# A change to a kernel

A Trainium2 kernel in raw Bass. Each change is traced through the code before it is run; then its result is given, and at the end why.

## The inputs

From the reference program:

~~~python
kernel_name = 'mk_adj_preln_d2_adj_r2_7ee320'
~~~

The reference program's inputs, by name, type and shape:

~~~text
x: float32 [8192, 128]
adj: float32 [8192, 8192]
L0_gnn_W: float32 [128, 128]
L0_gnn_b: float32 [128]
L1_gnn_gcn_w: float32 [128, 128]
L1_gnn_gcn_b: float32 [128]
L1_gnn_ln_g: float32 [128]
L1_gnn_ln_b: float32 [128]
L1_gnn_w_in: float32 [128, 512]
L1_gnn_conv_w: float32 [256, 4]
L1_gnn_conv_b: float32 [256]
L1_gnn_w_xp: float32 [256, 40]
L1_gnn_w_dt: float32 [8, 256]
L1_gnn_b_dt: float32 [256]
L1_gnn_A_log: float32 [256, 16]
L1_gnn_D_skip: float32 [256]
L1_gnn_w_out: float32 [256, 128]
~~~

## The kernel

This version passes the check below. Parts that the changes do not touch are left out, as marked.

~~~python
import itertools
from contextlib import ExitStack
import concourse.bass as bass
from concourse import mybir
P = 128
N = 8192
F = 128
DI = 256
DS = 16
RANK = 8
HALVES = DI // P
STRIP = 1024
NS = N // STRIP
TPS = STRIP // P
BJ = 256
JT = BJ // P
NB = N // BJ
BPS = STRIP // BJ
BLOCK = JT * STRIP
MM = 512
RING = 7
RING_A = RING + 1
RING_C = 4
T = 512
NCH = N // T
ARENA = 25 * STRIP + T + 8
CPS = STRIP // T
CT = T // P
NBC = 2 * DS
RANKS = NBC
LOW = 2 * NBC
KP = LOW + NBC
KD = KP + RANK
CONV = 4
LN_EPS = 1e-5
DEG_EPS = 1e-9
HSB = 12
AHEAD = 12
KEPT = 1
DEGREE = 1
GCN, BIAS, STATS, AGGREGATE, NORMALISE = -26, -25, -23, -19, -18
TRANSPOSE, XZ, SILU, DBC, SPLIT = -14, (-13, -11, -9, -8), -8, -7, -6
DT, SOFTPLUS, WEIGHTED_U = -5, -4, -3
QSUM, NSUM = (11, 11, 10, 8), 6
LOAD_X1, SKIP, GATE, OUT, RESIDUAL, STORE = 22, 21, 22, 30, 32, 33
PJ = 2 * JT
S1B = 3
CSB = 3
SPARED = 3
SLOT_US = 4.2
F32 = mybir.dt.float32
F32R = mybir.dt.float32r
ALU = mybir.AluOpType
ACT = mybir.ActivationFunctionType
def pass_a_order(i):
    lower, upper = list(range(BPS * i)), list(range(BPS * (i + 1), NB))
    total, products = len(lower) + len(upper), len(lower)
    return [(lower if (n + 1) * products // total > n * products // total else upper).pop(0) for n in range(total)]
def chunk_at(g, stage):
    k, n = divmod(g - stage, DS)
    return k if n == 0 and 0 <= k < NCH else None
def build(nc, adj, x, w0t, b0, gcn_w, gcn_b, ln_g, ln_b, w_in, conv_rows, conv_b, w_x, w_dt, b_dt, a_log, d_skip,
          w_out, ident_in, out):
    x1_dram = nc.dram_tensor("x1_scratch", (P, N // P * F), F32, kind="Internal").ap()
    lower0_dram = nc.dram_tensor("lower0_scratch", (P, N), F32, kind="Internal").ap()
    c_dram = nc.dram_tensor("c_scratch", (NCH, DS * T), F32, kind="Internal").ap()
    upper1_dram = nc.dram_tensor("upper1_scratch", (P, N), F32, kind="Internal").ap()
    loads = [("A", i, s) for i in range(NS) for s in pass_a_order(i)]
    loads += [("B", i, s) for i in reversed(range(NS)) for s in reversed(range(BPS * (i + 1), NB))]
    pairs_of = {k: list(range((k // CPS + 1) * BPS // 2)) for k in range(NCH)}
    for k in (2, 3):
        pairs_of[k] = pairs_of[k][BPS // 2:] + pairs_of[k][:BPS // 2]
    loads += [("C", k, p) for k, n in ((2, BPS // 2), (3, 1)) for p in pairs_of[k][:n]]
    loads += [("C", k, p) for k in (0, 1) for p in pairs_of[k]]
    loads += [("C", k, p) for k, n in ((2, BPS // 2), (3, 1)) for p in pairs_of[k][n:]]
    loads += [("C", k, p) for k in range(4, NCH) for p in pairs_of[k]]
    load_at = {key: q for q, key in enumerate(loads)}
    slot_of, turn_of, last_in_slot = [], [], []
    for phase, _, _ in loads:
# ... lines 80 to 98 left out
    for q, (phase, i, _) in enumerate(loads):
# ... lines 100 to 105 left out
    FIRST_SLOT, LAST_SLOT = GCN, DS * (NCH - 1) + STORE + 1
# ... lines 107 to 112 left out
    QUADS = DS // 4
    def small_us(g):
        us = 0.25
        for stage, cost in ((GCN, 1.2), (TRANSPOSE, 0.5), (XZ[0], 3.7), (XZ[1], 3.7), (XZ[2], 1.1), (XZ[3], 1.1),
                            (DBC, 2.0), (DT, 0.3), (DT + 1, 0.3), (OUT, 2.3)):
            us += cost if chunk_at(g, stage) is not None else 0
        return us + 1.75 * sum(chunk_at(g, DS // QUADS * n + QSUM[n]) is not None for n in range(QUADS))
# ... lines 120 to 148 left out
    misc_at = {key: m for m, key in enumerate(misc)}
    with ExitStack() as ctx:
        def sb(name, shape, dt=F32):
            return ctx.enter_context(nc.sbuf_tensor(name, shape, dt))
        def sem(name):
            return ctx.enter_context(nc.semaphore(name))
# ... lines 155 to 165 left out
        def work(cols):
            top[0] += cols
            assert top[0] <= ARENA
            return arena[:, top[0] - cols:top[0]]
# ... lines 170 to 179 left out
        top[0] = 0
        def work2(*dims):
            size = 1
            for d in dims:
                size *= d
            v = work(size)
            if len(dims) == 2:
                v = v.rearrange("p (a b) -> p a b", a=dims[0])
            return v
        s1 = [work2(T) for _ in range(S1B)]
        gbuf = work2(CT, F)
        h_t = work2(CONV + T)
        cv = work2(HALVES, T)
        u = [work2(HALVES, T) for _ in range(2)]
        sz = [work2(HALVES, T) for _ in range(2)]
        bcv = work2(T)
        dt = [work2(HALVES, T) for _ in range(2)]
        w = [work2(HALVES, T) for _ in range(2)]
        da = [work2(HALVES, T) for _ in range(3)]
        hs_pairs = [work2(2 * HALVES * T) for _ in range(HSB // 2 - RING + RING_C)]
        hs_pairs += [ring[:, r, :] for r in range(RING_C, RING)]
        hs = [hs_pairs[b // 2][:, b % 2 * HALVES * T:(b % 2 + 1) * HALVES * T].rearrange("p (a b) -> p a b", a=HALVES)
              for b in range(HSB)]
        csb = [work2(2, T) for _ in range(CSB)]
        yg = work2(HALVES, T)
        x1t = work2(CT, F)
        parts = [sb(f"parts{i}", [KD, T], F32R) for i in range(2)]
        ident = sb("ident", [P, P])
        pick = sb("pick", [KP, NBC], F32R)
        ones = sb("ones", [P, 1])
        w0t_sb = sb("w0t_sb", [P, F])
        b0_sb = sb("b0_sb", [P, F])
        gw_sb = sb("gw_sb", [P, F])
        gb_sb = sb("gb_sb", [P, F])
        ln_sb = sb("ln_sb", [P, 2])
        w_in_sb = sb("w_in_sb", [P, 2 * DI])
        w_conv = sb("w_conv", [P, CONV, DI])
        cols_sb = sb("cols_sb", [P, 3, HALVES])
        wx_sb = sb("wx_sb", [P, HALVES, KD])
        wdt_sb = sb("wdt_sb", [P, DI])
        wdt_parts = sb("wdt_parts", [KD, DI], F32R)
        a_sb = sb("a_sb", [P, HALVES, DS])
        wo_sb = sb("wo_sb", [P, HALVES, F])
# ... lines 223 to 230 left out
        ps = ctx.enter_context(nc.psum_tensor("ps", [P, 8, MM], F32))
# ... lines 232 to 277 left out
        pieces_done = sem("pieces_done")
        s1_ready = sem("s1_ready")
        misc_full = sem("misc_full")
        misc_free = sem("misc_free")
        relu_done = sem("relu_done")
        stats_done = sem("stats_done")
        halo_done = sem("halo_done")
        w_conv_ready = sem("w_conv_ready")
        u_ready = sem("u_ready")
        sz_ready = sem("sz_ready")
        bc_high = sem("bc_high")
        c_copied = sem("c_copied")
        dt_ready = sem("dt_ready")
        w_ready = sem("w_ready")
        b_ready = sem("b_ready")
        c_out = sem("c_out")
        c_in = [sem(f"c_in{i}") for i in range(CSB)]
        da_ready = sem("da_ready")
        dbu_done = sem("dbu_done")
        scan_done = sem("scan_done")
        state_saved = sem("state_saved")
        mult_done = sem("mult_done")
        pair_done = sem("pair_done")
        quad_in = sem("quad_in")
        quad_done = sem("quad_done")
        nsum_done = sem("nsum_done")
        y_free = sem("y_free")
        yg_ready = sem("yg_ready")
        x1t_in = sem("x1t_in")
        out_done = sem("out_done")
        NORM_C = 2 * NS
        block = ctx.enter_context(nc.Block())
        def tile_of(h, t):
            return h[:, t * F:(t + 1) * F]
        def rows(v, n):
            return v.rearrange("p (t f) -> p t f", t=n)
        def halves(v):
            return v.rearrange("p (h c) -> p h c", c=MM)
        def piece_of(blk, a):
            return blk.rearrange("p (c a m) -> p a c m", c=CPS, a=JT)[:, a]
        def slot_block(slot):
            return ring[:, slot, :] if slot < RING else eighth
        def misc_of(kind, k):
            return misc_ps
        def evacuated(eng, kind, k):
            eng.wait_ge(misc_free, misc_at[kind, k] + 1)
        QUAD_CHUNKS = NCH - SPARED
        def sums(k, n):
            if k < QUAD_CHUNKS:
                return QUADS * k + n // 4 + 1
            return QUADS * QUAD_CHUNKS + DS // 2 * (k - QUAD_CHUNKS) + n // 2 + 1
        weight_loads = [
            (ident[:, :], ident_in), (w0t_sb[:, :], w0t), (b0_sb[:, :], b0.to_broadcast([P, F])),
            (gw_sb[:, :], gcn_w), (gb_sb[:, :], gcn_b.to_broadcast([P, F])),
            (ln_sb[:, 0:1], ln_g), (ln_sb[:, 1:2], ln_b), (w_in_sb[:, :], w_in),
            (w_conv[:, :, :], conv_rows.to_broadcast([P, CONV * DI]).rearrange("p (k d) -> p k d", k=CONV)), (cols_sb[:, 0, :], conv_b), (cols_sb[:, 1, :], b_dt),
# ... lines 334 to 340 left out
        def _(sp):
            def load(q):
                _, i, s = loads[q]
                old = last_in_slot[q]
                if old is not None:
                    if old in adds_at:
                        sp.wait_ge(adds_done, adds_at[old])
                    if old in blocks_at:
                        sp.wait_ge(blocks_done, blocks_at[old])
                    if old in pieces_at:
                        sp.wait_ge(lo_ready, pieces_at[old])
                    sp.wait_ge(ring_in[slot_of[q]], 16 * (turn_of[q] - 1))
                if loads[q][0] == "C":
                    strip, c = divmod(i, CPS)
                    rows_in = adj[2 * s:2 * s + 2, strip, :, c * JT * T:(c + 1) * JT * T]
                    sp.dma_start(slot_block(slot_of[q]).rearrange("p (s a) -> p s a", s=2),
                                 rows_in.rearrange("s p a -> p s a")).then_inc(ring_in[slot_of[q]], 16)
                else:
                    sp.dma_start(slot_block(slot_of[q]), adj[s, i]).then_inc(ring_in[slot_of[q]], 16)
            for i in range(NS):
                for s in pass_a_order(i):
                    load(load_at["A", i, s])
                for b in range(BPS):
                    if i:
                        sp.wait_ge(adds_done, adds_per_strip * i)
                        sp.wait_ge(diag_done, i)
                        sp.wait_ge(diag_in[b], 16 * i)
                    sp.dma_start(diag[:, b, :], adj[BPS * i + b, i]).then_inc(diag_in[b], 16)
            first_c = load_at["C", 2, pairs_of[2][0]]
            for q in range(load_at["B", NS - 2, NB - 1], first_c):
                load(q)
            q = first_c
            for g in slots:
                pair = (g + 4) // 2
                if g % 2 == 0 and 0 <= pair < NCH * DS // 2:
                    k, n = divmod(2 * pair, DS)
                    if pair == 0:
                        sp.wait_ge(s1_ready, 2)
                    sp.wait_ge(c_out, 16 * (k + 1))
                    if pair >= CSB:
                        sp.wait_ge(mult_done, 2 * (pair - CSB) + 2)
                        sp.wait_ge(c_in[pair % CSB], 16 * (pair // CSB))
                    sp.dma_start(csb[pair % CSB], c_dram[k:k + 1, n * T:(n + 2) * T].rearrange("a (n t) -> a n t", n=2)
                                 .to_broadcast([P, 2, T])).then_inc(c_in[pair % CSB], 16)
                while q < len(loads) and block_end.get(last_in_slot[q], g) <= g:
                    load(q)
                    q += 1
            assert q == len(loads)
        @block.gpsimd
        def _(pool):
            nc.gpsimd.memset(wdt_sb[:, :], 0.0).then_inc(cleared, 1)
            nc.gpsimd.memset(wx_sb[:, :, RANKS:LOW], 0.0).then_inc(cleared, 1)
            nc.gpsimd.memset(ones[:, :], 1.0).then_inc(consts_done, 1)
            nc.gpsimd.memset(minus_half[:, :], -0.5).then_inc(consts_done, 1)
            nc.gpsimd.memset(state[:, :, :], 0.0).then_inc(consts_done, 1)
            pool_steps = itertools.count(1)
            def norm_scale(m, cols):
                pool.wait_ge(base_ready, m + 1)
                if m == 0:
                    pool.wait_ge(consts_done, 3)
                else:
                    pool.wait_ge(norm_ready, m)
                nc.gpsimd.tensor_scalar(nmr[:, 0:cols], mv[:, 0:cols, 0], -1.0, None, ALU.mult)
                nc.gpsimd.tensor_scalar(base[:, 0:cols], mv[:, 0:cols, 1], LN_EPS, None, ALU.add)\
                    .then_inc(pool_step, 1)
                pool.wait_ge(pool_step, next(pool_steps))
                nc.gpsimd.tensor_tensor(rstd[:, 0:cols], base[:, 0:cols], minus_half[:, 0:cols], ALU.pow)\
                    .then_inc(pow_done, 1)
                pool.wait_ge(pow_done, m + 1)
                nc.gpsimd.tensor_tensor(nmr[:, 0:cols], nmr[:, 0:cols], rstd[:, 0:cols], ALU.mult)\
                    .then_inc(norm_ready, 1)
            def degree_scale(m):
                pool.wait_ge(base_ready, m + 1)
                pool.wait_ge(consts_done, 3)
                pool.wait_ge(norm_ready, m)
                nc.gpsimd.tensor_tensor(rstd[:, :], base[:, :], minus_half[:, :], ALU.pow).then_inc(pow_done, 1)
            for i in range(NS):
                norm_scale(2 * i, TPS)
                degree_scale(2 * i + 1)
            for n in range(NS):
                norm_scale(2 * NS + n, TPS)
            for g in range(FIRST_SLOT, LAST_SLOT):
                k = chunk_at(g, AGGREGATE)
                if k is not None:
                    norm_scale(3 * NS + k, CT)
                k = chunk_at(g, WEIGHTED_U)
                if k:
                    if k >= 2:
                        pool.wait_ge(dbu_done, DS * (k - 1))
                    pool.wait_ge(dt_ready, k + 1)
                    pool.wait_ge(u_ready, k + 1)
                    nc.gpsimd.tensor_tensor(w[k % 2], dt[k % 2], u[k % 2], ALU.mult).then_inc(w_ready, 1)
                k = chunk_at(g, GATE)
                if k is not None:
                    pool.wait_ge(y_free, HALVES * (k + 1))
                    pool.wait_ge(sz_ready, k + 1)
                    nc.gpsimd.tensor_tensor(yg, yg, sz[k % 2], ALU.mult).then_inc(yg_ready, 1)
                if 0 <= g < NCH * DS:
                    buf = hs[g % HSB]
                    pool.wait_ge(state_saved, g + 1)
                    pool.wait_ge(c_in[g // 2 % CSB], 16 * (g // (2 * CSB) + 1))
                    c_row = csb[g // 2 % CSB][:, g % 2:g % 2 + 1, :].to_broadcast([P, HALVES, T])
                    nc.gpsimd.tensor_tensor(buf, buf, c_row, ALU.mult).then_inc(mult_done, 1)
                    k, n = divmod(g, DS)
                    if k < QUAD_CHUNKS and n % 4 == 2 and n >= 6:
                        q = g // 4 - 1
                        pool.wait_ge(quad_in, 16 * (q - k + 1))
                        first, second = (hs[(4 * q + j) % HSB] for j in range(2))
                        nc.gpsimd.tensor_tensor(first, first, second, ALU.add).then_inc(quad_done, 1)
                    if k < QUAD_CHUNKS and n % 4 == 3 and n < DS - 4:
                        pool.wait_ge(mult_done, g + 1)
                        pool.dma_start(hs_pairs[(g // 2 - 1) % (HSB // 2)], hs_pairs[g // 2 % (HSB // 2)],
                                       accum_op=ALU.add).then_inc(quad_in, 16)
                    if k < QUAD_CHUNKS and n % 2 and n >= DS - 4:
                        pool.wait_ge(mult_done, g + 1)
                        even = hs[(g - 1) % HSB]
                        nc.gpsimd.tensor_tensor(even, even, buf, ALU.add).then_inc(pair_done, 1)
                        if n == DS - 1:
                            pool.wait_ge(pair_done, 2 * (k + 1))
                            first = hs[(g - 3) % HSB]
                            nc.gpsimd.tensor_tensor(first, first, even, ALU.add).then_inc(quad_done, 1)
        @block.vector
        def _(dve):
            steps = [0]
            def step(ins):
                steps[0] += 1
                ins.then_inc(dve_step, 1)
                dve.wait_ge(dve_step, steps[0])
            powers = [0]
            def tile_stats(tiles, first=0):
                for t, v in enumerate(tiles, first):
                    ins = nc.vector.bn_stats(stats[:, t, :], v)
                return ins
            def norm_stats(tiles, taken=0):
                n = len(tiles)
                step(tile_stats(tiles[taken:], taken))
                aggregate(n)
            def aggregate(n):
                if powers[0]:
                    dve.wait_ge(norm_ready, powers[0])
                for t in range(n):
                    ins = nc.vector.bn_aggr(mv[:, t, :], stats[:, t, :])
                ins.then_inc(base_ready, 1)
                powers[0] += 1
# ... lines 485 to 498 left out
            def degree_base(i):
                dve.wait_ge(fold_done, i + 1)
                dve.wait_ge(normed, i + 1)
                powers[0] += 1
                nc.vector.tensor_scalar(base[:, :], ps_deg, DEG_EPS, None, ALU.add).then_inc(base_ready, 1)
            def scale_h0(i):
                dve.wait_ge(pow_done, powers[0])
                deg = dcol[:, i * TPS:(i + 1) * TPS]
                nc.vector.tensor_copy(deg, rstd[:, :]).then_inc(norm_ready, 1)
                dve.wait_ge(norm_ready, powers[0])
                hv = rows(h0[:, i * STRIP:(i + 1) * STRIP], TPS)
                nc.vector.tensor_tensor(hv, hv, deg.unsqueeze(2).to_broadcast([P, TPS, F]),
                                        ALU.mult).then_inc(h0_ready, 1)
            total_adds = 0
            for i in range(NS):
                order = [("ring", load_at["A", i, s]) for s in pass_a_order(i)] + [("diag", b) for b in range(BPS)]
                def arrived(where):
                    kind, q = where
                    if kind == "ring":
                        dve.wait_ge(ring_in[slot_of[q]], 16 * turn_of[q])
                        return slot_block(slot_of[q])
                    dve.wait_ge(diag_in[q], 16 * (i + 1))
                    return diag[:, q, :]
# ... lines 522 to 525 left out
                total_adds += 1
                nc.vector.tensor_tensor(acc, first, second, ALU.add).then_inc(adds_done, 1)
                for n, where in enumerate(order[2:]):
                    if n == DEGREE and i:
# ... lines 530 to 532 left out
                    if n == 4:
                        if i == 1:
                            constants()
                        if i == 2:
                            dve.wait_ge(wdt_placed, 16)
                            nc.vector.tensor_copy(wdt_parts[:, :], wdt_sb[0:KD, :]).then_inc(wdt_ready, 1)
                        dve.wait_ge(xs_in[i % 2], 16 * (i // 2 + 1))
                        if i:
# ... lines 541 to 544 left out
                    total_adds += 1
                    nc.vector.tensor_tensor(acc, acc, v, ALU.add).then_inc(adds_done, 1)
                dve.wait_ge(adds_done, total_adds)
                nc.vector.tensor_tensor(piece_of(acc, 0), piece_of(acc, 0), piece_of(acc, 1), ALU.add).then_inc(rows_summed, 1)
            degree_base(NS - 1)
            scale_h0(NS - 1)
# ... lines 551 to 607 left out
            for g in range(FIRST_SLOT, LAST_SLOT):
                for k in range(NCH):
# ... lines 610 to 613 left out
                    if k < CPS:
                        dve.wait_ge(l1_staged, NS - 1)
                        nc.vector.tensor_tensor(s1[k % S1B], sums_in, l1_stage[:, k * T:(k + 1) * T], ALU.add)\
                            .then_inc(s1_ready, 1)
                    elif k < CPS * (NS - 1):
                        dve.wait_ge(l1_back[k % S1B], 16 * ((k - CPS) // S1B + 1))
                        nc.vector.tensor_tensor(s1[k % S1B], sums_in, s1[k % S1B], ALU.add).then_inc(s1_ready, 1)
                    else:
                        dve.wait_ge(misc_full, misc_at["gcn", k - S1B] + 1)
                        nc.vector.tensor_copy(s1[k % S1B], sums_in).then_inc(s1_ready, 1)
                if 0 <= g < NCH * DS:
                    k, n = divmod(g, DS)
                    if n == 0:
                        dve.wait_ge(w_ready, k + 1)
                    dve.wait_ge(b_ready, g + 1)
                    if g:
                        dve.wait_ge(scan_done, 2 * g - 1)
                    nc.vector.tensor_tensor(dbu_ps[g % 2], w[k % 2],
                                            b_ps[g % 2].unsqueeze(1).to_broadcast([P, HALVES, T]), ALU.mult)\
                        .then_inc(dbu_done, 1)
                k = chunk_at(g, BIAS)
                if k is not None:
                    dve.wait_ge(misc_full, misc_at["gcn", k] + 1)
                    if k:
                        dve.wait_ge(misc_full, misc_at["tr", k - 1] + 1)
                    nc.vector.tensor_tensor(gbuf, rows(misc_of("gcn", k), CT),
                                            gb_sb[:, :].unsqueeze(1).to_broadcast([P, CT, F]), ALU.add)\
                        .then_inc(misc_free, 1)
                for t in range(CT):
# ... lines 643 to 648 left out
                        if t == CT - 1:
                            ins.then_inc(stats_done, 1)
                k = chunk_at(g, AGGREGATE)
                if k is not None:
                    dve.wait_ge(stats_done, k + 1)
                    aggregate(CT)
                for h in range(HALVES):
                    k = chunk_at(g, SKIP + h)
                    if k is None:
                        continue
                    if h == 0:
                        dve.wait_ge(nsum_done, sums(k, DS - 1))
                        if k:
                            dve.wait_ge(misc_full, misc_at["out", k - 1] + 1)
                    nc.vector.scalar_tensor_tensor(yg[:, h, :], u[k % 2][:, h, :], cols_sb[:, 2, h:h + 1],
                                                   y_ps[:, h, :], ALU.mult, ALU.add).then_inc(y_free, 1)
                k = chunk_at(g, RESIDUAL)
                if k is not None:
                    dve.wait_ge(misc_full, misc_at["out", k] + 1)
                    dve.wait_ge(x1t_in, 16 * (k + 1))
                    nc.vector.tensor_tensor(x1t, rows(misc_of("out", k), CT), x1t, ALU.add)\
                        .then_inc(misc_free, 1)
                if 0 <= g < NCH * DS:
                    k, n = divmod(g, DS)
                    dve.wait_ge(da_ready, g + 1)
                    if k:
                        dve.wait_ge(state_saved, g - DS + 1)
                    if g >= HSB:
                        k_old, n_old = divmod(g - HSB, DS)
                        if k_old < QUAD_CHUNKS and n_old % 4:
                            dve.wait_ge(quad_done, (g - HSB) // 4 + 1)
                        else:
                            dve.wait_ge(nsum_done, sums(k_old, n_old))
                    dve.wait_ge(dbu_done, g + 1)
                    for h in range(HALVES):
                        nc.vector.tensor_tensor_scan(hs[g % HSB][:, h, :], da[g % 3][:, h, :], dbu_ps[g % 2][:, h, :],
                                                     state[:, h, n:n + 1], ALU.mult, ALU.add).then_inc(scan_done, 1)
                k = chunk_at(g, SPLIT)
                if k is not None:
                    dve.wait_ge(bc_high, k + 1)
                    low = parts[k % 2][LOW:KD, :]
                    nc.vector.tensor_tensor(low, misc_of("dbc", k)[LOW:KD, :], low.bitcast(F32), ALU.subtract)\
                        .then_inc(misc_free, 1)
                if chunk_at(g, WEIGHTED_U) == 0:
                    dve.wait_ge(dt_ready, 1)
                    nc.vector.tensor_tensor(w[0], dt[0], u[0], ALU.mult).then_inc(w_ready, 1)
        @block.tensor
        def _(pe):
            def arrived(q):
                pe.wait_ge(ring_in[slot_of[q]], 16 * turn_of[q])
                return slot_block(slot_of[q])
            def product(acc, h, s, blk, start, stop):
                for a in range(JT):
                    for c in range(STRIP // MM):
                        last = nc.tensor.matmul(acc[:, c, :], tile_of(h, JT * s + a),
                                                blk[:, (c * JT + a) * MM:(c * JT + a + 1) * MM],
                                                start=start and a == 0, stop=stop and a == JT - 1)
                return last
            pe.wait_ge(consts_done, 3)
            def diagonal(i):
                pe.wait_ge(h0_ready, i + 1)
                for b in range(BPS):
                    pe.wait_ge(diag_in[b], 16 * (i + 1))
                    last = product(acc0[i % 2], h0, BPS * i + b, diag[:, b, :], i == 0 and b == 0, b == BPS - 1)
                last.then_inc(diag_done, 1)
            def fold(i):
                pe.wait_ge(rows_summed, i + 1)
                if i:
                    pe.wait_ge(h0_ready, i)
                for t in range(TPS):
                    col = t // CT * JT * MM + t % CT * P
                    last = nc.tensor.matmul(ps_deg[:, t:t + 1], rowacc[i % 2][:, col:col + P], ones[:, :],
                                            start=True, stop=True)
                last.then_inc(fold_done, 1)
# ... lines 723 to 738 left out
            def through_w(n, i):
                if n == 0:
                    pe.wait_ge(part_ready, NS)
                    src = l0_sums[i % 2]
                else:
                    pe.wait_ge(s0_ready, n)
                    pe.wait_ge(x1_ready, n)
                    src = s0
                for t in range(TPS):
                    last = nc.tensor.matmul(ps_w[:, t // CT, t % CT * F:(t % CT + 1) * F],
                                            src[:, t * P:(t + 1) * P], w0t_sb[:, :], start=True, stop=True)
                last.then_inc(w_done, 1)
# ... lines 751 to 762 left out
            def split_product(acc, r, a, layer, start, stop):
                buf, blk = r % 2, r // JT
                for adj_part, h_part in ((0, 0), (0, 1), (1, 0)):
                    if adj_part:
                        pe.wait_ge(lo_ready, r + 1)
                    for c in range(STRIP // MM):
                        last = nc.tensor.matmul(
                            acc[:, c, :], h_parts[:, blk % 2, layer, h_part, a * F:(a + 1) * F],
                            adj_parts[:, buf, adj_part, c * MM:(c + 1) * MM],
                            start=start and (adj_part, h_part) == (0, 0), stop=stop and adj_part == 1)
                return last
# ... lines 774 to 792 left out
            def c_products(mms):
                for k, p, j in mms:
# ... lines 795 to 797 left out
                    if first and j == 0:
                        if k <= 3:
                            pe.wait_ge(normed, NORM_C - k // 2)
                        else:
                            pe.wait_ge(s1_ready, k - 1)
                    last = nc.tensor.matmul(acc_c[k % 2] if k >= 2 else y_ps[:, k, :], tile_of(h1, PJ * p + j),
                                            blk[:, j * T:(j + 1) * T],
# ... lines 805 to 807 left out
            def use_misc(key):
                if misc_at[key]:
                    pe.wait_ge(misc_free, misc_at[key])
                return misc_ps
            c_products(products[FIRST_SLOT - 1])
            for g in range(FIRST_SLOT, LAST_SLOT):
# ... lines 814 to 821 left out
                for n in range(QUADS):
                    k = chunk_at(g, 4 * n + QSUM[n])
                    if k is not None and k < QUAD_CHUNKS:
                        pe.wait_ge(quad_done, QUADS * k + n + 1)
                        if n == 0 and k:
                            pe.wait_ge(y_free, HALVES * k)
                        for h in range(HALVES):
                            last = nc.tensor.matmul(y_ps[:, h, :], ident[:, :], hs[(DS * k + 4 * n) % HSB][:, h, :],
                                                    start=n == 0, stop=n == QUADS - 1)
                        last.then_inc(nsum_done, 1)
                G, odd = divmod(g - NSUM, 2)
                if not odd and QUAD_CHUNKS * DS // 2 <= G < NCH * DS // 2:
                    pair = G % (DS // 2)
                    pe.wait_ge(mult_done, 2 * G + 2)
                    if pair == 0:
                        pe.wait_ge(y_free, HALVES * (G // (DS // 2)))
                    for j in range(2):
                        for h in range(HALVES):
                            last = nc.tensor.matmul(y_ps[:, h, :], ident[:, :], hs[(2 * G + j) % HSB][:, h, :],
                                                    start=pair == 0 and j == 0,
                                                    stop=pair == DS // 2 - 1 and j == 1)
                    last.then_inc(nsum_done, 1)
                k = chunk_at(g, GCN)
                if k is not None:
                    pe.wait_ge(s1_ready, k + 1)
                    m_ps = use_misc(("gcn", k))
                    for t in range(CT):
                        last = nc.tensor.matmul(m_ps[:, t * F:(t + 1) * F], s1[k % S1B][:, t * P:(t + 1) * P],
                                                gw_sb[:, :], start=True, stop=True)
                    last.then_inc(misc_full, 1)
                k = chunk_at(g, OUT)
                if k is not None:
                    pe.wait_ge(yg_ready, k + 1)
                    m_ps = use_misc(("out", k))
                    for t in range(CT):
                        for h in range(HALVES):
                            last = nc.tensor.matmul(m_ps[:, t * F:(t + 1) * F], yg[:, h, t * P:(t + 1) * P],
                                                    wo_sb[:, h, :], start=h == 0, stop=h == HALVES - 1)
                    last.then_inc(misc_full, 1)
                k = chunk_at(g, TRANSPOSE)
                if k is not None:
                    pe.wait_ge(normed, NORM_C + k + 1)
                    m_ps = use_misc(("tr", k))
                    for t in range(CT):
                        last = nc.tensor.transpose(m_ps[:, t * P:(t + 1) * P], gbuf[:, t, :], ident[:, :])
                    last.then_inc(misc_full, 1)
                for c in range(2 * HALVES):
                    k = chunk_at(g, XZ[c])
                    if k is not None:
                        evacuated(pe, "tr", k)
                        m_ps = use_misc((f"xz{c}", k))
                        if c < HALVES:
                            pe.wait_ge(halo_done, k + 1)
                            pe.wait_ge(w_conv_ready, 1)
                            for tap in range(CONV):
                                last = nc.tensor.matmul(m_ps, w_conv[:, tap, c * P:(c + 1) * P],
                                                        h_t[:, 1 + tap:1 + tap + T],
                                                        start=tap == 0, stop=tap == CONV - 1)
                        else:
                            last = nc.tensor.matmul(m_ps, w_in_sb[:, c * P:(c + 1) * P], h_t[:, CONV:CONV + T],
                                                    start=True, stop=True)
                        last.then_inc(misc_full, 1)
                k = chunk_at(g, DBC)
                if k is not None:
                    pe.wait_ge(u_ready, k + 1)
                    m_ps = use_misc(("dbc", k))
                    for h in range(HALVES):
                        last = nc.tensor.matmul(m_ps[0:KD, :], wx_sb[:, h, :], u[k % 2][:, h, :],
                                                start=h == 0, stop=h == HALVES - 1)
                    last.then_inc(misc_full, 1)
                for h in range(HALVES):
                    k = chunk_at(g, DT + h)
                    if k is not None:
                        pe.wait_ge(wdt_ready, 1)
                        evacuated(pe, "dbc", k)
                        pe.wait_ge(c_copied, k + 1)
                        m_ps = use_misc((f"dt{h}", k))
                        nc.tensor.matmul(m_ps, wdt_parts[:, h * P:(h + 1) * P], parts[k % 2][:, :],
                                         start=True, stop=True).then_inc(misc_full, 1)
                c_products(products[g])
        @block.scalar
        def _(act):
            def load_xs(n, i):
                act.dma_start(xs[n % 2], x[:, i * STRIP:(i + 1) * STRIP]).then_inc(xs_in[n % 2], 16)
# ... lines 906 to 910 left out
            def normalise(src, dst, n, func):
                for t in range(n):
                    last = nc.scalar.activation(dst[t], src[t], func, bias=nmr[:, t:t + 1], scale=rstd[:, t:t + 1])
                last.then_inc(normed, 1)
            act.wait_ge(weights_in, 16 * n_weights)
            nc.scalar.activation(a_sb[:, :, :], a_sb[:, :, :], ACT.Exp).then_inc(a_done, 1)
            def move_part(i):
                act.wait_ge(diag_done, i + 1)
                if i >= 2:
                    act.wait_ge(l0_out[i % 2], 16 * (i // 2))
                nc.scalar.activation(halves(l0_sums[i % 2]), acc0[i % 2], ACT.Copy).then_inc(part_ready, 1)
                if i < NS - 1:
                    act.wait_ge(part_ready, i + 1)
                    act.dma_start(lower0_dram[:, i * STRIP:(i + 1) * STRIP], l0_sums[i % 2])\
                        .then_inc(l0_out[i % 2], 16)
# ... lines 926 to 939 left out
            def load_l0(n):
                i = NS - 1 - n
                act.dma_start(l0_sums[i % 2], lower0_dram[:, i * STRIP:(i + 1) * STRIP]).then_inc(l0_back[i % 2], 16)
# ... lines 943 to 975 left out
            def move_layer1(n, i):
                q = load_at["B", i, BPS * (i + 1)]
                if n:
                    act.wait_ge(pieces_done, pieces_at[q])
                else:
                    act.wait_ge(blocks_done, blocks_at[q])
                if n:
                    act.wait_ge(l1_out, 16 * n)
                nc.scalar.activation(halves(l1_stage), acc1, ACT.Copy).then_inc(l1_staged, 1)
                act.wait_ge(l1_staged, n + 1)
                act.dma_start(upper1_dram[:, i * STRIP:(i + 1) * STRIP], l1_stage).then_inc(l1_out, 16)
# ... lines 987 to 996 left out
                        layer1_input(n)
            move_layer1(NS - 2, 0)
            layer1_input(NS - 1)
            act.wait_ge(w_done, NS)
            act.wait_ge(normed, NORM_C)
            def evacuate(key, dst, **more):
                act.wait_ge(misc_full, misc_at[key] + 1)
                src = misc_of(*key)[0:dst.shape[0], :]
                nc.scalar.activation(dst, src, ACT.Identity if more else ACT.Copy, **more)\
                    .then_inc(misc_free, 1)
            def silu_u(k):
                evacuated(act, "xz1", k)
                nc.scalar.activation(u[k % 2], cv, ACT.Silu).then_inc(u_ready, 1)
            for g in range(FIRST_SLOT, LAST_SLOT):
                if 1 <= g <= NCH * DS:
                    act.wait_ge(scan_done, 2 * g)
                    n = (g - 1) % DS
                    nc.scalar.activation(state[:, :, n:n + 1], hs[(g - 1) % HSB][:, :, T - 1:T], ACT.Copy)\
                        .then_inc(state_saved, 1)
                if 0 <= g + 2 < NCH * DS:
                    k, n = divmod(g + 2, DS)
                    if n == 0:
                        act.wait_ge(dt_ready, k + 1)
                    for h in range(HALVES):
                        last = nc.scalar.activation(da[(g + 2) % 3][:, h, :], dt[k % 2][:, h, :], ACT.Exp,
                                                    scale=a_sb[:, h, n:n + 1])
                    last.then_inc(da_ready, 1)
                if g == TRANSPOSE:
                    for b in range(2):
                        act.wait_ge(x1_out[b], 16 * NS // 2)
                    act.wait_ge(l1_out, 16 * (NS - 1))
                for k in range(CPS, CPS * (NS - 1)):
                    if max(handover[k] - 4, TRANSPOSE) == g:
                        if k >= S1B:
                            act.wait_ge(misc_full, misc_at["gcn", k - S1B] + 1)
                        act.dma_start(s1[k % S1B], upper1_dram[:, k * T:(k + 1) * T]).then_inc(l1_back[k % S1B], 16)
                k = chunk_at(g, LOAD_X1)
                if k is not None:
                    act.wait_ge(out_done, 16 * k)
                    act.dma_start(x1t, rows(x1_dram[:, k * T:(k + 1) * T], CT)).then_inc(x1t_in, 16)
                k = chunk_at(g, BIAS)
                if k is not None:
                    evacuated(act, "gcn", k)
                    nc.scalar.activation(gbuf, gbuf, ACT.Relu).then_inc(relu_done, 1)
                k = chunk_at(g, TRANSPOSE)
                if k is not None:
                    if k:
                        evacuated(act, "tr", k - 1)
                        nc.scalar.activation(h_t[:, 1:CONV], h_t[:, T + 1:T + CONV], ACT.Copy).then_inc(halo_done, 1)
                        act.wait_ge(halo_done, k + 1)
                    else:
                        nc.scalar.activation(h_t[:, 1:CONV], ident[:, 0:CONV - 1], ACT.Copy, scale=0.0)\
                            .then_inc(halo_done, 1)
                    evacuate(("tr", k), h_t[:, CONV:CONV + T], scale=ln_sb[:, 0:1], bias=ln_sb[:, 1:2])
                for c in range(2 * HALVES):
                    k = chunk_at(g, XZ[c])
                    if k is None:
                        continue
                    if c < HALVES:
                        evacuate((f"xz{c}", k), cv[:, c, :], bias=cols_sb[:, 0, c:c + 1], scale=1.0)
                        if (c, k) == (1, 0):
                            silu_u(0)
                    else:
                        if k >= 2:
                            act.wait_ge(yg_ready, k - 1)
                        evacuate((f"xz{c}", k), sz[k % 2][:, c - HALVES, :])
                k = chunk_at(g, SILU)
                if k is not None:
                    if k:
                        silu_u(k)
                    evacuated(act, "xz3", k)
                    nc.scalar.activation(sz[k % 2], sz[k % 2], ACT.Silu).then_inc(sz_ready, 1)
                k = chunk_at(g, DBC)
                if k is not None:
                    act.wait_ge(misc_full, misc_at["dbc", k] + 1)
                    if k:
                        evacuated(act, "dbc", k - 1)
                        act.wait_ge(c_out, 16 * k)
                    nc.scalar.activation(parts[k % 2][:, :], misc_of("dbc", k)[0:KD, :], ACT.Copy).then_inc(bc_high, 1)
                    nc.scalar.activation(bcv[0:2 * DS, :], misc_of("dbc", k)[0:2 * DS, :], ACT.Copy)\
                        .then_inc(c_copied, 1)
                    act.wait_ge(c_copied, k + 1)
                    act.dma_start(c_dram[k:k + 1, :].rearrange("a (n t) -> (a n) t", n=DS), bcv[DS:2 * DS, :])\
                        .then_inc(c_out, 16)
                for h in range(HALVES):
                    k = chunk_at(g, DT + h)
                    if k is not None:
                        if k >= 2 and h == 0:
                            act.wait_ge(w_ready, k - 1)
                        evacuate((f"dt{h}", k), dt[k % 2][:, h, :], bias=cols_sb[:, 1, h:h + 1], scale=1.0)
                k = chunk_at(g, SOFTPLUS)
                if k is not None:
                    evacuated(act, "dt1", k)
                    nc.scalar.activation(dt[k % 2], dt[k % 2], ACT.Softplus).then_inc(dt_ready, 1)
                k = chunk_at(g, NORMALISE)
                if k is not None:
# ... lines 1093 to 1096 left out
                if k is not None:
                    evacuated(act, "out", k)
                    act.dma_start(rows(out[:, k * T:(k + 1) * T], CT), x1t).then_inc(out_done, 16)
            act.wait_ge(out_done, 16 * NCH)
def kernel(x, adj, L0_gnn_W, L0_gnn_b, L1_gnn_gcn_w, L1_gnn_gcn_b, L1_gnn_ln_g, L1_gnn_ln_b, L1_gnn_w_in,
           L1_gnn_conv_w, L1_gnn_conv_b, L1_gnn_w_xp, L1_gnn_w_dt, L1_gnn_b_dt, L1_gnn_A_log, L1_gnn_D_skip,
# ... lines 1103 to 1106 left out
    def by_halves(a):
        a = np.asarray(a)
        return a.reshape(HALVES, P, -1).transpose(1, 0, 2)
    def column(a):
        return np.asarray(a).reshape(P, 1)
# ... lines 1112 to 1133 left out
    for name, a in laid_out.items():
        arrays[name] = np.ascontiguousarray(a)
        args[name] = nc.dram_tensor(name, arrays[name].shape, F32, kind="ExternalInput").ap()
    out = nc.dram_tensor("out", (P, N), F32, kind="ExternalOutput").ap()
# ... lines 1138 to 1141 left out
~~~

## The check

Each version is built for the chip and then run in the instruction-level simulator with its race detector on. The run must end, and the outputs must be finite and agree with the reference within bounds. A version can fail by a data race, a semaphore race, a deadlock, NaN or inf, wrong values, a read of memory that it has not written, or a refusal by the build. The simulator fills memory that was never written with NaN and refuses most reads of bytes that still belong to an earlier tile. The race detector takes semaphore waits and drains, with what follows from them, as order. Queue order serves between TensorE's matmuls and transposes, except in the row-tile case below; on another engine it does not order a compute instruction's write after an earlier compute instruction's read, whatever the distance. It also counts as data races, when nothing orders them, two engines on one PSUM bank and 32-partition quadrant, reads included; two matmuls from different row tiles of one tiling mode into one bank and quadrant; and two Pool instructions in which different Q7 cores both read or both write the same 16 partitions, the cores being counted from each operand's start partition. A wait on an engine's compute instruction covers its earlier compute instructions. Most reads of SBUF or PSUM bytes last written under another tensor's name are refused, padding included.

## Change 1, to the kernel above

~~~diff
--- before.py
+++ after.py
@@ -20,7 +20,7 @@
 MM = 512
 RING = 7
 RING_A = RING + 1
-RING_C = 4
+RING_C = 5
 T = 512
 NCH = N // T
 ARENA = 25 * STRIP + T + 8
@@ -39,13 +39,14 @@
 KEPT = 1
 DEGREE = 1
 GCN, BIAS, STATS, AGGREGATE, NORMALISE = -26, -25, -23, -19, -18
-TRANSPOSE, XZ, SILU, DBC, SPLIT = -14, (-13, -11, -9, -8), -8, -7, -6
-DT, SOFTPLUS, WEIGHTED_U = -5, -4, -3
+TRANSPOSE, XZ, SILU_U, SILU_Z, DBC, SPLIT = -14, (-13, -11, -5, -4), -10, -3, -9, -8
+DT, SOFTPLUS, WEIGHTED_U = -7, -6, -4
 QSUM, NSUM = (11, 11, 10, 8), 6
-LOAD_X1, SKIP, GATE, OUT, RESIDUAL, STORE = 22, 21, 22, 30, 32, 33
+HALF_ADD = (7, 11, 14)
+LOAD_X1, SKIP, GATE, OUT, RESIDUAL, STORE = 22, 21, 23, 30, 32, 33
 PJ = 2 * JT
 S1B = 3
-CSB = 3
+CSB = 4
 SPARED = 3
 SLOT_US = 4.2
 F32 = mybir.dt.float32
@@ -189,8 +190,7 @@
         s1 = [work2(T) for _ in range(S1B)]
         gbuf = work2(CT, F)
         h_t = work2(CONV + T)
-        cv = work2(HALVES, T)
-        u = [work2(HALVES, T) for _ in range(2)]
+        u = [work2(HALVES, T) for _ in range(3)]
         sz = [work2(HALVES, T) for _ in range(2)]
         bcv = work2(T)
         dt = [work2(HALVES, T) for _ in range(2)]
@@ -200,8 +200,7 @@
         hs_pairs += [ring[:, r, :] for r in range(RING_C, RING)]
         hs = [hs_pairs[b // 2][:, b % 2 * HALVES * T:(b % 2 + 1) * HALVES * T].rearrange("p (a b) -> p a b", a=HALVES)
               for b in range(HSB)]
-        csb = [work2(2, T) for _ in range(CSB)]
-        yg = work2(HALVES, T)
+        csb = [work2(T) for _ in range(CSB)]
         x1t = work2(CT, F)
         parts = [sb(f"parts{i}", [KD, T], F32R) for i in range(2)]
         ident = sb("ident", [P, P])
@@ -371,17 +370,15 @@
                 load(q)
             q = first_c
             for g in slots:
-                pair = (g + 4) // 2
-                if g % 2 == 0 and 0 <= pair < NCH * DS // 2:
-                    k, n = divmod(2 * pair, DS)
-                    if pair == 0:
-                        sp.wait_ge(s1_ready, 2)
+                row = g + 3
+                if 0 <= row < NCH * DS:
+                    k, n = divmod(row, DS)
                     sp.wait_ge(c_out, 16 * (k + 1))
-                    if pair >= CSB:
-                        sp.wait_ge(mult_done, 2 * (pair - CSB) + 2)
-                        sp.wait_ge(c_in[pair % CSB], 16 * (pair // CSB))
-                    sp.dma_start(csb[pair % CSB], c_dram[k:k + 1, n * T:(n + 2) * T].rearrange("a (n t) -> a n t", n=2)
-                                 .to_broadcast([P, 2, T])).then_inc(c_in[pair % CSB], 16)
+                    if row >= CSB:
+                        sp.wait_ge(mult_done, row - CSB + 1)
+                        sp.wait_ge(c_in[row % CSB], 16 * (row // CSB))
+                    sp.dma_start(csb[row % CSB], c_dram[k:k + 1, n * T:(n + 1) * T].to_broadcast([P, T]))\
+                        .then_inc(c_in[row % CSB], 16)
                 while q < len(loads) and block_end.get(last_in_slot[q], g) <= g:
                     load(q)
                     q += 1
@@ -429,28 +426,28 @@
                         pool.wait_ge(dbu_done, DS * (k - 1))
                     pool.wait_ge(dt_ready, k + 1)
                     pool.wait_ge(u_ready, k + 1)
-                    nc.gpsimd.tensor_tensor(w[k % 2], dt[k % 2], u[k % 2], ALU.mult).then_inc(w_ready, 1)
+                    nc.gpsimd.tensor_tensor(w[k % 2], dt[k % 2], u[k % 3], ALU.mult).then_inc(w_ready, 1)
                 k = chunk_at(g, GATE)
                 if k is not None:
                     pool.wait_ge(y_free, HALVES * (k + 1))
                     pool.wait_ge(sz_ready, k + 1)
-                    nc.gpsimd.tensor_tensor(yg, yg, sz[k % 2], ALU.mult).then_inc(yg_ready, 1)
+                    nc.gpsimd.tensor_tensor(u[k % 3], u[k % 3], sz[k % 2], ALU.mult).then_inc(yg_ready, 1)
                 if 0 <= g < NCH * DS:
                     buf = hs[g % HSB]
                     pool.wait_ge(state_saved, g + 1)
-                    pool.wait_ge(c_in[g // 2 % CSB], 16 * (g // (2 * CSB) + 1))
-                    c_row = csb[g // 2 % CSB][:, g % 2:g % 2 + 1, :].to_broadcast([P, HALVES, T])
+                    pool.wait_ge(c_in[g % CSB], 16 * (g // CSB + 1))
+                    c_row = csb[g % CSB].unsqueeze(1).to_broadcast([P, HALVES, T])
                     nc.gpsimd.tensor_tensor(buf, buf, c_row, ALU.mult).then_inc(mult_done, 1)
                     k, n = divmod(g, DS)
-                    if k < QUAD_CHUNKS and n % 4 == 2 and n >= 6:
-                        q = g // 4 - 1
-                        pool.wait_ge(quad_in, 16 * (q - k + 1))
-                        first, second = (hs[(4 * q + j) % HSB] for j in range(2))
-                        nc.gpsimd.tensor_tensor(first, first, second, ALU.add).then_inc(quad_done, 1)
                     if k < QUAD_CHUNKS and n % 4 == 3 and n < DS - 4:
                         pool.wait_ge(mult_done, g + 1)
                         pool.dma_start(hs_pairs[(g // 2 - 1) % (HSB // 2)], hs_pairs[g // 2 % (HSB // 2)],
                                        accum_op=ALU.add).then_inc(quad_in, 16)
+                    if k < QUAD_CHUNKS and n in HALF_ADD:
+                        q = QUADS * k + HALF_ADD.index(n)
+                        pool.wait_ge(quad_in, 16 * (q - k + 1))
+                        first, second = (hs[(4 * q + j) % HSB] for j in range(2))
+                        nc.gpsimd.tensor_tensor(first, first, second, ALU.add).then_inc(quad_done, 1)
                     if k < QUAD_CHUNKS and n % 2 and n >= DS - 4:
                         pool.wait_ge(mult_done, g + 1)
                         even = hs[(g - 1) % HSB]
@@ -658,9 +655,7 @@
                         continue
                     if h == 0:
                         dve.wait_ge(nsum_done, sums(k, DS - 1))
-                        if k:
-                            dve.wait_ge(misc_full, misc_at["out", k - 1] + 1)
-                    nc.vector.scalar_tensor_tensor(yg[:, h, :], u[k % 2][:, h, :], cols_sb[:, 2, h:h + 1],
+                    nc.vector.scalar_tensor_tensor(u[k % 3][:, h, :], u[k % 3][:, h, :], cols_sb[:, 2, h:h + 1],
                                                    y_ps[:, h, :], ALU.mult, ALU.add).then_inc(y_free, 1)
                 k = chunk_at(g, RESIDUAL)
                 if k is not None:
@@ -855,7 +850,7 @@
                     m_ps = use_misc(("out", k))
                     for t in range(CT):
                         for h in range(HALVES):
-                            last = nc.tensor.matmul(m_ps[:, t * F:(t + 1) * F], yg[:, h, t * P:(t + 1) * P],
+                            last = nc.tensor.matmul(m_ps[:, t * F:(t + 1) * F], u[k % 3][:, h, t * P:(t + 1) * P],
                                                     wo_sb[:, h, :], start=h == 0, stop=h == HALVES - 1)
                     last.then_inc(misc_full, 1)
                 k = chunk_at(g, TRANSPOSE)
@@ -886,7 +881,7 @@
                     pe.wait_ge(u_ready, k + 1)
                     m_ps = use_misc(("dbc", k))
                     for h in range(HALVES):
-                        last = nc.tensor.matmul(m_ps[0:KD, :], wx_sb[:, h, :], u[k % 2][:, h, :],
+                        last = nc.tensor.matmul(m_ps[0:KD, :], wx_sb[:, h, :], u[k % 3][:, h, :],
                                                 start=h == 0, stop=h == HALVES - 1)
                     last.then_inc(misc_full, 1)
                 for h in range(HALVES):
@@ -1006,7 +1001,7 @@
                     .then_inc(misc_free, 1)
             def silu_u(k):
                 evacuated(act, "xz1", k)
-                nc.scalar.activation(u[k % 2], cv, ACT.Silu).then_inc(u_ready, 1)
+                nc.scalar.activation(u[k % 3], u[k % 3], ACT.Silu).then_inc(u_ready, 1)
             for g in range(FIRST_SLOT, LAST_SLOT):
                 if 1 <= g <= NCH * DS:
                     act.wait_ge(scan_done, 2 * g)
@@ -1053,17 +1048,20 @@
                     if k is None:
                         continue
                     if c < HALVES:
-                        evacuate((f"xz{c}", k), cv[:, c, :], bias=cols_sb[:, 0, c:c + 1], scale=1.0)
+                        if c == 0 and k >= 3:
+                            act.wait_ge(misc_full, misc_at["out", k - 3] + 1)
+                        evacuate((f"xz{c}", k), u[k % 3][:, c, :], bias=cols_sb[:, 0, c:c + 1], scale=1.0)
                         if (c, k) == (1, 0):
                             silu_u(0)
                     else:
                         if k >= 2:
                             act.wait_ge(yg_ready, k - 1)
                         evacuate((f"xz{c}", k), sz[k % 2][:, c - HALVES, :])
-                k = chunk_at(g, SILU)
-                if k is not None:
-                    if k:
-                        silu_u(k)
+                k = chunk_at(g, SILU_U)
+                if k:
+                    silu_u(k)
+                k = chunk_at(g, SILU_Z)
+                if k is not None:
                     evacuated(act, "xz3", k)
                     nc.scalar.activation(sz[k % 2], sz[k % 2], ACT.Silu).then_inc(sz_ready, 1)
                 k = chunk_at(g, DBC)
~~~

### Trace

1. Hunks in order.
   - `RING_C` 4→5: C loads get ring slot 4, and `hs_pairs` takes 4 arena pairs plus `ring` slots 5 and 6.
   - Stages: XZ2/XZ3 go to -5/-4, SILU splits into `SILU_U` -10 and `SILU_Z` -3, DBC -9, SPLIT -8, DT -7, SOFTPLUS -6, `WEIGHTED_U` -4, GATE 23. `HALF_ADD = (7, 11, 14)` is new. `CSB` becomes 4.
   - `cv` and `yg` go, and `u` has three buffers. `csb` holds single rows.
   - SP: one C row per slot (`row = g + 3`); the `s1_ready` wait goes.
   - Pool: `u[k % 3]` in `w` and in the gate, single C rows, and the half-add block moves below the accumulating DMA.
   - DVE: SKIP writes `u` in place; the `misc_full` wait on `out` goes.
   - PE: OUT and DBC read `u[k % 3]`.
   - ACT: xz0/xz1 land in `u`, with a new wait on `out` of k-3; SiLU runs in place.

2. Space, in units of T = 512 columns. s1 3, gbuf 1, h_t 1 plus 4 columns, u 6, sz 4, bcv 1, dt 4, w 4, da 6, hs pairs 16, csb 4, x1t 1: 51T + 4. `ARENA` is 25·1024 + 512 + 8 = 51T + 8, so four columns remain. Pairs number 6-7+5 = 4, plus ring slots 5 and 6, making the six that `HSB = 12` needs.

3. Does the moved stage table break the order on the single `misc_ps` bank? Modulo 16, the PE slots are TR 2, XZ0 3, XZ1 5, GCN 6, DBC 7, DT 9 and 10, XZ2 11, XZ3 12, OUT 14. No two collide. The `misc` list itself is left out, but `use_misc` waits for `misc_free` to reach the key's index. After DBC comes DT0, and `pe.wait_ge(c_copied, k + 1)` with `evacuated(pe, "dbc", k)` covers both readers of the bank. During SPLIT, DVE reads partitions 64–103 while ACT copies 0–31, which are different quadrants.

4. Can a `u` buffer be overwritten too early? Chunk k fills `u[k % 3]` at slots 16k-13 and 16k-11 and is read by OUT at 16k+30. Chunk k+3 writes it at 16k+35 behind `act.wait_ge(misc_full, misc_at["out", k - 3] + 1)`. With k = 3, that is OUT of chunk 0 at slot 30 against XZ0 at slot 35. OUT waited for `yg_ready`, and Pool's gate waited for `y_free`, so DVE and Pool are covered too.

5. Is SKIP in place safe against Pool's earlier read of `u` for `w`? DVE executes `dve.wait_ge(w_ready, k + 1)` at n = 0, before SKIP at 16k+21. PE's DBC read precedes the `nsum_done` that DVE waits for. Pool's own later write in GATE follows `y_free`, so its earlier read is ordered through DVE. For k = 0, DVE itself computes `w[0]` and waits for `w_ready` 1 at slot 0. Operands are one SBUF tensor, one PSUM tensor and a pointer scalar: at most one PSUM tensor, as the Trainium skill's PSUM page requires. The dropped `misc_full` wait guarded `yg`, which no longer exists.

6. In-place SiLU: `silu_u(k)` begins with `evacuated(act, "xz1", k)`, whose last increment comes from ACT's own evacuation into `u`. Both halves are therefore complete. For k = 0 it runs at -11, and DBC at -9 waits for `u_ready` 1.

7. Does `sz` or the new GATE slot form a cycle? XZ2 of chunk k at 16k-5 waits for `yg_ready` k-1, given by GATE of k-2 at 16k-9; that waits for SKIP at 16k-11 and 16k-10. All of it points backward. `h_t` is next rewritten at 16k+2, after ACT has consumed xz3 at 16k-4.

8. The removed `sp.wait_ge(s1_ready, 2)` before the first C row: row 0 is loaded at slot -3 after `c_out` 16. That DMA follows ACT's DBC(0), hence PE's DBC(0) at -9, which PE issues after GCN(1) at -10 with its `s1_ready` 2 wait. The order survives by that chain. The earlier arena layout is left out, so nothing beyond that chain can be read about those bytes.

9. C rows: row 4 goes in at slot 1, waiting for `mult_done` 1 and `c_in[0]` 16. Pool at slot 4 waits for `c_in[0]` 32. Row 255 goes in at slot 252, waiting for `mult_done` 252 and `c_in[3]` 16·63. Each buffer's semaphore is drained before its next DMA, so no increments mix here.

10. Now the moved half-add, with `quad_in` as one semaphore. Before the change, chunk 0 ran: n = 3 issues DMA q0; n = 6 waits for `quad_in` 16; n = 7 issues q1; n = 10 waits for 32; n = 11 issues q2; n = 14 waits for 48. Each DMA was issued after Pool had waited out the one before.

11. After the change, n = 3 issues q0, adding pair 1 into pair 0. At n = 7 Pool first meets `n % 4 == 3 and n < DS - 4` and issues q1, `.then_inc(quad_in, 16)`. Only then does `n in HALF_ADD` run, with q = 0: `pool.wait_ge(quad_in, 16 * (q - k + 1))`, which is 16. Does anything order q0's end before q1's issue? Pool's waits in slots 4 to 7 are on `state_saved`, `c_in` and `mult_done`. None follows from q0's completion: scans of slots 4 to 7 write other buffers, and reuse of buffer 0 at slot 12 comes later. `quad_in` has no other wait in the printed code.

12. So two DMAs are in flight on one semaphore while Pool waits for 16. The Trainium skill's DMA page says all 16 engines of a Pool-issued DMA post their own +1, that DMAs through one engine are not ordered by the queue, and that with two in flight on one semaphore a count can be filled by the later DMA's early completions. Here some of q1's increments can stand in for q0's, and the add would then read pair 0 while q0 still accumulates. Four slots of elapsed time are no order.

13. It repeats at n = 11: q2 is issued, then Pool waits for 32 for q1. The wait at n = 14 for 48 is sound, since every DMA issued so far must have finished. A middle chunk, k = 5, waits for 16·16 at n = 7 with its second DMA already issued. Chunks from `QUAD_CHUNKS` = 13 onward skip the block; in chunk 12 the fault is still present.

14. Remaining: DVE's reuse at g = 13 waits for `quad_done` 1, given at Pool slot 7; PE's `QSUM` slots 11, 15 and 18 follow 7, 11 and 14. No deadlock arises.

15. Ranking: the one fault found is the `quad_in` wait of steps 11 and 12, which depends on program order and not on timing, and is first met at slot 7 of chunk 0. A data race on pair 0 is its consequence, but the direct fault is a wait that increments of two unordered DMAs can meet. The forecast is a semaphore race.

Verdict before the run: it fails with a semaphore race (chance of passing: 5 in 100).

### Result

The version failed with a semaphore race.

~~~text
SemaphoreRace: Pool (I-2933) waits for semaphore $179 quad_in >= 16, which can be met by Pool (I-2917) (incremented it to 16) and also by Pool (I-2931) (incremented it to 32): on hardware the wait may pass after either.
~~~

## Trying a fix

Steps 11 and 12 name this fault. I-2917 is the accumulating DMA of n = 3, I-2931 that of n = 7, and I-2933 the half-add waiting for 16. The wait must precede the next issue; restoring that order also mends n = 11 (step 13).

~~~diff
--- before.py
+++ after.py
@@ -440,8 +440,4 @@
                     nc.gpsimd.tensor_tensor(buf, buf, c_row, ALU.mult).then_inc(mult_done, 1)
                     k, n = divmod(g, DS)
-                    if k < QUAD_CHUNKS and n % 4 == 3 and n < DS - 4:
-                        pool.wait_ge(mult_done, g + 1)
-                        pool.dma_start(hs_pairs[(g // 2 - 1) % (HSB // 2)], hs_pairs[g // 2 % (HSB // 2)],
-                                       accum_op=ALU.add).then_inc(quad_in, 16)
                     if k < QUAD_CHUNKS and n in HALF_ADD:
                         q = QUADS * k + HALF_ADD.index(n)
@@ -449,4 +445,8 @@
                         first, second = (hs[(4 * q + j) % HSB] for j in range(2))
                         nc.gpsimd.tensor_tensor(first, first, second, ALU.add).then_inc(quad_done, 1)
+                    if k < QUAD_CHUNKS and n % 4 == 3 and n < DS - 4:
+                        pool.wait_ge(mult_done, g + 1)
+                        pool.dma_start(hs_pairs[(g // 2 - 1) % (HSB // 2)], hs_pairs[g // 2 % (HSB // 2)],
+                                       accum_op=ALU.add).then_inc(quad_in, 16)
                     if k < QUAD_CHUNKS and n % 2 and n >= DS - 4:
                         pool.wait_ge(mult_done, g + 1)
~~~

Pool now waits for 16 at n = 7 and 32 at n = 11 before it issues the next DMA, and 48 at n = 14 before the next chunk, so at most one accumulating DMA is outstanding. The slots in HALF_ADD, the counts and the space stay as they were. No new wait cycle appears. The remaining risk is a later fault in the left-out arena or misc lines that the first stop hid, so a pass is likely. Chance of passing: 86 in 100.

The patched version passed the check.

The run confirms that the swapped order closes the race; the patched version was not run on a chip. The patch cures the fault: each of the three DMAs of a chunk is waited out before Pool issues another. It takes back the move of the half-add below the DMA, and with it the overlap of two accumulations, but keeps `HALF_ADD`. The same block mends n = 11, though no run tested that place alone.

## Why change 1 failed

The deciding rule is on the Trainium skill's DMA page: two DMAs in flight on one semaphore can let a wait pass before the first has landed, with stale data seen on trn2. Before the change, each DMA was waited for ahead of the next issue: one slot ahead within a chunk, and five slots ahead from n = 14 to n = 3 of the next chunk. A chip could be harmed, since the add could read pair 0 while q0 still accumulates. That harm was not run here.

The trace in hindsight. The forecast of the trace was right. Steps 10 to 12 decided it: they compared the old order (wait at 6, issue at 7) with the new one (issue, then wait, both at 7). Step 13's count recomputes: chunk 5 has q = 20, and 16 · (20 − 5 + 1) is 16 · 16. The patched version keeps the rest of the change, so the doubts over the arena, in-place `u`, single C rows and stage slots close for the simulator. Step 3 leaned on the left-out `misc` list, and step 8 left the earlier arena layout open; neither bears on the fault.

To carry over. When a wait is moved past the issue of the next DMA that increments the same semaphore, check whether the earlier DMA has already been waited for. If not, partial increments of both can fill the count: the wait goes back ahead of the issue, or it counts every DMA issued so far on that semaphore, as the wait at n = 14 does, or each DMA in flight gets its own semaphore.
